# A change to a kernel

A Trainium2 kernel in raw Bass. Each change is traced through the code before it is run; then its result is given, and at the end why.

## The inputs

From the reference program:

~~~python
kernel_name = 'mk_gnn_preln_d4_gnn_r16_e12ce8'
~~~

The reference program's inputs, by name, type and shape:

~~~text
x: float32 [3125, 48]
src: int32 [100000]
dst: int32 [100000]
edge_attr_40: float32 [100000, 40]
edge_weight: float32 [100000]
edge_weight1: float32 [100000, 1]
node_type_119: int32 [3125]
node_vec: float32 [3125]
L0_gnn_Wq: float32 [4, 48, 48]
L0_gnn_gq: float32 [4, 48]
L0_gnn_bq: float32 [4, 48]
L0_gnn_Wk: float32 [4, 48, 48]
L0_gnn_gk: float32 [4, 48]
L0_gnn_bk: float32 [4, 48]
L0_gnn_Wm: float32 [4, 48, 48]
L0_gnn_Wu: float32 [4, 96, 48]
L0_gnn_go: float32 [4, 48]
L0_gnn_bo: float32 [4, 48]
L0_gnn_F1W: float32 [40, 48]
L0_gnn_F1b: float32 [48]
L0_gnn_F2W: float32 [48, 48]
L0_gnn_F2b: float32 [48]
L0_gnn_gn: float32 [48]
L0_gnn_bn: float32 [48]
L0_gnn_emb: float32 [119, 32]
L0_gnn_adapt: float32 [32, 32]
L3_gnn_timestep: float32 [1]
L3_gnn_Wtm: float32 [128, 128]
L3_gnn_btm: float32 [128]
L3_gnn_W_in: float32 [48, 144]
L3_gnn_b_in: float32 [144]
L3_gnn_g_in: float32 [144]
L3_gnn_be_in: float32 [144]
L3_gnn_Wt1: float32 [128, 432]
L3_gnn_bt1: float32 [432]
L3_gnn_Wc1: float32 [144, 432]
L3_gnn_bc1: float32 [432]
L3_gnn_g1: float32 [432]
L3_gnn_be1: float32 [432]
L3_gnn_Wt2: float32 [128, 144]
L3_gnn_bt2: float32 [144]
L3_gnn_Wc2: float32 [432, 144]
L3_gnn_bc2: float32 [144]
L3_gnn_g2: float32 [144]
L3_gnn_be2: float32 [144]
L3_gnn_W_out: float32 [144, 48]
L3_gnn_b_out: float32 [48]
L3_gnn_g_out: float32 [48]
L3_gnn_be_out: float32 [48]
~~~

## The kernel

This version passes the check below. Parts that the changes do not touch are left out, as marked.

~~~python
import math
from contextlib import ExitStack, contextmanager
import numpy as np
import concourse.bass as bass
from concourse import mybir
from concourse.alu_op_type import AluOpType as ALU
ACT = mybir.ActivationFunctionType
F32 = mybir.dt.float32
BF16 = mybir.dt.bfloat16
F8 = mybir.dt.float8e4
I32 = mybir.dt.int32
I16 = mybir.dt.int16
U32 = mybir.dt.uint32
AX = mybir.AxisListType.X
P = 128
N, E, H, RBF, LAYERS, G = 3125, 100000, 48, 40, 4, 32
NB = -(-N // P)
# ... lines 18 to 41 left out
C3, C9, T = 144, 432, 128
# ... lines 43 to 45 left out
    def __init__(self, eng, sem):
        self.eng, self.sem, self.n = eng, sem, 0
    def __call__(self, ins):
        self.n += 1
        ins.then_inc(self.sem, 1)
        self.eng.wait_ge(self.sem, self.n)
class LoopLink:
    def __init__(self, eng, sem, i, per):
        self.eng, self.sem, self.i, self.per, self.n = eng, sem, i, per, 0
    def __call__(self, ins):
        self.n += 1
        ins.then_inc(self.sem, 1)
        self.eng.wait_ge(self.sem, self.i * self.per + self.n)
@contextmanager
def stage(nc, name, *sems):
    handles = [nc.alloc_semaphore(f"{name}_{s}") for s in sems]
    with nc.Block(name) as block:
        yield (block, *handles)
    nc.clear_and_free_semaphores(handles)
    nc.all_engine_barrier()
class Memory:
    def __init__(self, nc, ctx):
        self.nc, self.ctx = nc, ctx
    def sb(self, name, shape, dt=F32):
        return self.ctx.enter_context(self.nc.sbuf_tensor(f"sb_{name}", shape, dt))
def bc(ap, n):
    return ap.unsqueeze(2).to_broadcast([ap.shape[0], ap.shape[1], n])
def high(ap):
    return ap.bitcast(BF16)[:, 1::2] if len(ap.shape) == 2 else ap.bitcast(BF16)[:, :, 1::2]
# ... lines 75 to 94 left out
        def _(pool):
            pool.iota(c["iota"][:], [[1, P]], base=0, channel_multiplier=0, allow_small_or_imprecise_dtypes=True)
            pool.iota(c["part"][:], [[0, 1]], base=0, channel_multiplier=1,
                      allow_small_or_imprecise_dtypes=True).then_inc(made, 1)
# ... lines 99 to 111 left out
    NS = TW // SET
# ... lines 113 to 116 left out
    AHEAD, RANK, SPILL, SRANK, COLDS, PLACE = 2, 3, 4, 5, 6, 7
# ... lines 118 to 140 left out
    tmp = m.sb("bk_tmp", [P, SET, NB])
# ... lines 142 to 149 left out
    place, part = m.sb("bk_place", [P, SET]), m.sb("bk_part", [P, SET])
# ... lines 151 to 156 left out
    h, sq = nodes[:, 0], nodes[:, 1]
    cut, far, wgt = (match[:].rearrange("p r e -> p (r e)").bitcast(F32)[:, TW * i:TW * i + TW] for i in range(3))
    embT = hid[0:G]
    rest = match[:].rearrange("p r e -> p (r e)").bitcast(F32)[:, 0:NB * GT].rearrange("p (b f) -> p b f", f=GT)
# ... lines 161 to 176 left out
            def load(u):
                sp.wait_ge(s_mixed, u - 3)
                sp.dma_start(attrT[:, u % 4, :], a["eaT"][u]).then_inc(s_attr[u % 4], 16)
# ... lines 180 to 430 left out
            def pairs(s):
                dve.wait_ge(s_match, 4 * (s + 1))
                dve.tensor_reduce(within[:, s % 4, :], match[:, s % MR, :].rearrange("p (t e) -> p t e", e=P), AX, ALU.add
                                  ).then_inc(s_within, 1)
# ... lines 435 to 571 left out
def spill_again(nc, c, ps, m, list1, wins, mask1, mask2, trips, ncold, spill_dst, spill_at, got, pos):
# ... lines 573 to 576 left out
    total = m.sb("sp_total", [P, NB, NW])
    upto_c = m.sb("sp_upto_c", [P, NB + 1])
    over = m.sb("sp_over", [P, NB], BF16)
    row = m.sb("sp_row", [P, TW + 1])
# ... lines 581 to 583 left out
    HALF = 13
    halves = [(0, HALF), (HALF, NB)]
# ... lines 586 to 588 left out
        def _(sp):
            sp.dma_start(got[:], list1[0:HOT, :].rearrange("(i p k) w -> p i k w", p=P, k=KT)[:, :, NW, R_CW:REC]
                         ).then_inc(s_got, 16)
        @block.gpsimd
        def _(pool):
            pool.iota(dump[:], [[P, NB]], base=DUMP2, channel_multiplier=1, allow_small_or_imprecise_dtypes=True)
            pool.iota(row[:], [[P, TW + 1]], base=0, channel_multiplier=1,
                      allow_small_or_imprecise_dtypes=True).then_inc(s_iota, 1)
# ... lines 597 to 665 left out
def layer_norm(nc, name, x, out, tmp, gain=None, bias=None, relu=False, eps=1e-5):
# ... lines 667 to 691 left out
            def _(act):
                act.wait_ge(s_var, 1)
                act.sqrt(std[:], var[:]).then_inc(s_std, 1)
# ... lines 695 to 699 left out
        def _(pe):
            for g, bs in enumerate(groups):
                for j, b in enumerate(bs):
                    ins = pe.transpose(ps[0:f, g, P * j:P * j + P], x[:, b, :], c["ident"][:])
                ins.then_inc(turned, 1)
        @block.scalar
        def _(act):
            for g, bs in enumerate(groups):
                act.wait_ge(turned, g + 1)
                n = len(bs) * P
                act.copy(xT[0:f, 4 * P * g:4 * P * g + n], ps[0:f, g, 0:n]).then_inc(copied, 1)
# ... lines 711 to 724 left out
        def _(act):
            for g, bs in enumerate(groups):
                act.wait_ge(summed, g + 1)
                act.copy(out[:, bs[0]:bs[-1] + 1, :],
                         ps[:, g % 8, 0:f * len(bs)].rearrange("p (b f) -> p b f", f=f)).then_inc(copied, 1)
# ... lines 730 to 732 left out
        def _(sp):
            for dst, src in pairs:
                sp.dma_start(dst, src).then_inc(landed, 16)
            sp.wait_ge(landed, 16 * len(pairs))
def node_rows(nc, c, ps, a, layer, h, logm, vec, wqk, wm, wmT, wub, wu, queryp, table, queries, acc, nmax, near, ahead, m):
# ... lines 738 to 741 left out
    W = H1 + KH
# ... lines 743 to 749 left out
    sq = m.sb("nr_sq", [P, 2, 10, H])
# ... lines 751 to 753 left out
    rest = m.sb("nr_rest", [P, 2, 5, W])
# ... lines 755 to 766 left out
    at = lambda v: v[bass.ds(layer, 1)].rearrange("o k f -> (o k) f")
    row = lambda v: v[bass.ds(layer, 1), :].rearrange("o f -> (o f)").partition_broadcast(P)
# ... lines 769 to 869 left out
            def root(i):
                act.wait_ge(s_var, i + 1)
                act.sqrt(var[:, CS[i], :], var[:, CS[i], :]).then_inc(s_std, 1)
# ... lines 873 to 939 left out
def gate_edges(nc, c, ps, m, list1, lists, table0, spill_dst, starts, embp, acc, w1, dead, second, choice):
    list2, spilt, place2, w2 = second
    sel, off, tops, base, wbase = choice
    EARLY, BACK = 12, 8
# ... lines 944 to 1191 left out
def attend(nc, c, ps, m, lists, table, near, hotT_s, hotT_d, queryp, dead, sel, acc, nmax, spill_dst, cold):
# ... lines 1193 to 1197 left out
    RG = [range(k, min(k + 4, KT)) for k in range(0, KT, 4)]
# ... lines 1199 to 1209 left out
    rows = m.sb("at_rows", [3 * KT, 2, P], BF16)
    others, left = m.sb("at_others", [P, 2, 12, P], BF16), m.sb("at_left", [P, 2, 4 * P])
# ... lines 1212 to 1536 left out
    none, src, loc = (m.sb(f"cg_{k}", [P, 1]) for k in ("none", "src", "loc"))
    idx = m.sb("cg_idx", [P, 2], U32)
    got, emb = m.sb("cg_got", [P, 3, GT], BF16), m.sb("cg_emb", [P, 3, G], BF16)
    row, erow = m.sb("cg_row", [P, GT]), m.sb("cg_erow", [P, G])
# ... lines 1541 to 1578 left out
        def _(act):
            for g, ks in enumerate(groups):
                act.wait_ge(s_turned2, g + 1)
                act.copy(hotT2[:, ks[0]:ks[-1] + 1, :],
                         ps[:, 1 + g % 2, 0:P * len(ks)].rearrange("p (k e) -> p k e", e=P), saturate=False).then_inc(s_copied2, 1)
# ... lines 1584 to 1619 left out
def cold_softmax(nc, c, ps, name, m, rows, width, words, table, dots, mask, trips, kind, base, acc, nmax):
# ... lines 1621 to 1623 left out
    KV = KH if dots is not None else H1
    rec = m.sb(f"{name}_rec", [P, width])
    none, at, loc, score, old, shrink = (m.sb(f"{name}_{k}", [P, 1]) for k in (
        "none", "at", "loc", "score", "old", "shrink"))
# ... lines 1628 to 1631 left out
    row, orow = m.sb(f"{name}_row", [P, KV]), m.sb(f"{name}_orow", [P, H1])
# ... lines 1633 to 1637 left out
        def _(sp):
            view = rows.rearrange("(t p) w -> t p w", p=P)
            with sp.Fori(0, trips_of(sp, trips, n_trips)) as i:
                sp.wait_ge(s_step, i * PER + 1)
                sp.dma_start(rec[:], view[bass.ds(sp.snap(i >> bits).with_bounds(min_val=0, max_val=mask.shape[1] - 1), 1)].rearrange("o p w -> (o p) w")).then_inc(s_rec, 16)
# ... lines 1643 to 1662 left out
        def _(act):
            with act.Fori(0, trips_of(act, trips, n_trips)) as i:
                act.wait_ge(s_max, i + 1)
                act.activation(prob[:], ps[:, 0, 0:P], ACT.Exp, bias=ntop[:, 0:1]).then_inc(s_prob, 1)
                act.activation(shrink[:], old[:], ACT.Exp).then_inc(s_prob, 1)
# ... lines 1668 to 1716 left out
    at, loc, score, old, shrink = (m.sb(f"cu_{k}", [P, 1]) for k in ("at", "loc", "score", "old", "shrink"))
    top, ntop = m.sb("cu_top", [P, 1]), m.sb("cu_ntop", [P, 1])
    row, orow = m.sb("cu_row", [P, KH]), m.sb("cu_orow", [P, H1])
# ... lines 1720 to 1798 left out
            def root(i):
                act.wait_ge(s_var, i + 1)
                act.sqrt(var[:, CS[i]], var[:, CS[i]]).then_inc(s_std, 1)
# ... lines 1802 to 1894 left out
def weigh_edges(nc, c, ps, m, lists, table, w1, w1_2, sel, off, nmax, prob, spill_src, far, hotT_next, hot_next):
    RG = [range(k, min(k + 8, NW)) for k in range(0, NW, 8)]
# ... lines 1897 to 1901 left out
    rows = m.sb("we_rows", [3 * KT, 2, P], BF16)
# ... lines 1903 to 1925 left out
        def _(pool):
            for k in range(NW):
                pool.indirect_dma_start(far[:, k].rearrange("p n f -> p (n f)"), None, table,
                                        bass.IndirectOffsetOnAxis(spill_src[:, k:k + 1], 0)).then_inc(s_far, 16)
            pool.wait_ge(s_far, 16 * NW)
# ... lines 1931 to 2012 left out
def gather_sums(nc, c, ps, m, lists, far, hotT, hot, hp, prob, acc):
# ... lines 2014 to 2017 left out
    PB = 10
    VB = (0, 1, 6, 7)
    SL, SV, LAG = hot.shape[1], 6, 4
    val = m.sb("gs_val", [P, SV, 10, 3, H1])
    zero = m.sb("gs_zero", [P, PB * H1], BF16)
    halves = lambda v, n, k: high(val[:, v % SV, 0:n, k, :])
    with stage(nc, "sums1", "zero", "h", "val0", "val1", "rest", "split2", "sum", "out", *[f"src{k}" for k in range(SL)],
# ... lines 2025 to 2028 left out
        loads = lambda j: sum(1 for i in range(2, j) if i % SL == j % SL)
# ... lines 2030 to 2040 left out
        def _(pool):
            for v in range(U):
                n, x = len(TAKE[v % Q]), val[:, v % SV]
                pool.wait_ge(s_rest, v + 1)
                pool.tensor_tensor(x[:, 0:n, 2, :], x[:, 0:n, 1, :], halves(v, n, 1), ALU.subtract).then_inc(s_split2, 1)
        @block.tensor
        def _(pe):
# ... lines 2048 to 2058 left out
            def total(j, q):
# ... lines 2060 to 2063 left out
                for x, k in enumerate(TAKE[q]):
                    at = H1 * (k % PB)
# ... lines 2066 to 2112 left out
BANKS = []
# ... lines 2114 to 2128 left out
def count_buckets(pe, ps, ring, i, s_in, s_used):
    for pc, (lo, hi) in enumerate(PIECES):
        x = NP3 * i + pc
        pe.wait_ge(s_in[x % 4], 32 * (x // 4 + 1))
        for k in range(lo, hi):
            n = BANK_OF[k]
            a, w, at = WIN[k] - BANKS[n][0], WEND[k] - WIN[k], P * (k - lo)
            pe.matmul(ps[:, n, a:a + w], ring[:, x % 4, at:at + P], ring[:, x % 4, PW + at:PW + at + w], start=False,
                      stop=(k == LAST_OF[n])).then_inc(s_used, 1)
def count_edges(nc, c, m, ps, lists, spill_at, C, spare, top):
    ACT_BANKS = 4
    DVE_BANKS = len(BANKS) - ACT_BANKS
    SL, HELD = 3, 23
# ... lines 2142 to 2145 left out
    SLOT = [i % 3 if i < HELD - 2 else (i - HELD) % 2 for i in range(NB)]
# ... lines 2147 to 2153 left out
    with stage(nc, "count", "iota", "none", "made", "spilt", "used", "copied", "copied_v", *[f"in{k}" for k in range(SL)]) as (
# ... lines 2155 to 2163 left out
        def _(pool):
            pool.iota(iota[:], [[1, NP]], base=0, channel_multiplier=0).then_inc(s_iota, 1)
            pool.memset(none[:], 0.0).then_inc(s_none, 1)
        @block.tensor
        def _(pe):
            for i in range(NB):
                pe.wait_ge(s_made, 2 * i + 2)
                src, dst = ring[SLOT[i]][:, 0, :], ring[SLOT[i]][:, 1, :]
                for n, (a, b) in enumerate(BANKS):
# ... lines 2173 to 2182 left out
                    for k in OF_BANK[n]:
                        at, w = WIN[k] - a, WEND[k] - WIN[k]
# ... lines 2185 to 2187 left out
        def _(act):
            for i in range(NB):
                for n, (a, b) in enumerate(BANKS[:ACT_BANKS]):
                    act.wait_ge(s_used, NW * i + LAST_OF[n] + 1)
                    act.activation(C[:, i, a:b], ps[:, n, 0:b - a], ACT.Relu, accum_out=top[:, i, n:n + 1]).then_inc(s_copied, 1)
# ... lines 2193 to 2208 left out
def count_cold(nc, c, m, ps, list1, ncold, trips, C, added):
# ... lines 2210 to 2215 left out
    row = wide[:].bitcast(F32)[:, 0:CAP // P]
    with stage(nc, "count_cold", "iota", "step", "ends", "made", "summed") as (block, s_iota, s_step, s_ends, s_made, s_summed):
        @block.gpsimd
        def _(pool):
            pool.iota(row, [[P, CAP // P]], base=0, channel_multiplier=1, allow_small_or_imprecise_dtypes=True)
            pool.iota(base[:], [[P, 32]], base=0, channel_multiplier=0, allow_small_or_imprecise_dtypes=True)
            pool.iota(iota[:], [[1, NP]], base=0, channel_multiplier=0).then_inc(s_iota, 1)
# ... lines 2223 to 2267 left out
def recount(nc, c, m, ps, lists, list1, spill_at, ncold, trips, C, spare, over_dram, many):
# ... lines 2269 to 2274 left out
    row = wide[:].bitcast(F32)[:, 0:CAP // P]
# ... lines 2276 to 2281 left out
        def _(sp):
            with needed(sp, many):
                rows_of_edges(sp, lists, ring, s_in, s_used)
# ... lines 2285 to 2376 left out
            def _(dve):
                dve.tensor_tensor(out, p, q, ALU.add)
# ... lines 2379 to 2381 left out
        def _(dve):
            link = Link(dve, step)
            divide(link, 1e-8, tmp[:])
            link(dve.tensor_tensor(h[:], h[:], tmp[:], ALU.add))
# ... lines 2386 to 2392 left out
        def _(dve):
            dve.memset(wu[:], 0.0)
# ... lines 2395 to 2412 left out
def second_part(nc, c, ctx, ps, x, h, tmp, lists, list1, list2, w1, w1_2, w2, sel, off, wbase, mask, mask2, trips):
# ... lines 2414 to 2417 left out
    sums = m.sb("sums1", [P, NB, H1])
# ... lines 2419 to 2423 left out
    with ExitStack() as ctx0:
        t = Memory(nc, ctx0)
        tab, rest = t.sb("tab1", [P, NB, H1]), t.sb("tab1_rest", [P, NB, H1])
# ... lines 2427 to 2446 left out
    for name, rows, width, words, msk, kind in (
            ("cold1", list1[COLD:COLD + CAP, :], REC, (R_SRC, R_DST, R_W1), mask[:, 0:TW], (1, 6)),
            ("cold2", list2[COLD2:COLD2 + CAP2, :], 3, (1, 2, 0), mask2, (3, 6))):
# ... lines 2450 to 2472 left out
        def _(act):
            act.wait_ge(step, 4)
            act.activation(tmp[:], tmp[:], ACT.Exp).then_inc(s_exp, 1)
def needed(eng, many):
    return eng.If(eng.value_load(many[0:1, 0:1], min_val=0, max_val=1) > 0)
class Left:
    RING = 5
    SEMS = tuple(f"piece{k}" for k in range(RING)) + ("pieces", "left_added")
    def __init__(self, dram, many):
        self.dram, self.many = dram, many
    def room(self, m, name):
        self.piece = m.sb(f"{name}_piece", [P, self.RING, P], BF16)
    def load(self, sp, *sems):
# ... lines 2486 to 2491 left out
    def products(self, pe, out, rows, *sems, C=None):
        landed, s_pieces, s_added = sems[0:self.RING], *sems[self.RING:]
# ... lines 2494 to 2505 left out
def degrees(nc, c, m, ps, C, dinv, many, again, left, top, x, h, tmp, start):
# ... lines 2507 to 2511 left out
        def _(act):
            act.wait_ge(s_var, 1)
            act.sqrt(var[:], var[:]).then_inc(s_std, 1)
# ... lines 2515 to 2546 left out
    with ExitStack() as ctx, stage(nc, "deg_left", *Left.SEMS) as (block, *sems):
        s_added = sems[-1]
        left.room(Memory(nc, ctx), "deg")
        @block.sync
        def _(sp):
            with needed(sp, many):
                left.load(sp, *sems)
        @block.tensor
        def _(pe):
            with needed(pe, many):
                left.products(pe, ps[:, 5, 0:1], lambda s: c["onesb"][:, 0:1], *sems, C=C)
# ... lines 2558 to 2566 left out
        def _(act):
            act.sqrt(dinv[:], dinv[:]).then_inc(s_root, 1)
        @block.vector
        def _(dve):
            dve.wait_ge(s_root, 1)
            dve.reciprocal(dinv[:], dinv[:])
class Norm:
    SEMS = ("rows", "ready", "normsum", "normstep", "var", "root")
    SUM_AT = (7, 14)
    def __init__(self, c, ps, m, name, y, sq, rows, loads, relu_before=False, relu_after=False, eps=1e-5):
        self.c, self.ps, self.y, self.sq, self.rows, self.loads = c, ps, y, sq, rows, loads
        self.relu_before, self.relu_after, self.eps = relu_before, relu_after, eps
        self.mean, self.var, self.part = (m.sb(f"{name}_{k}", [P, H]) for k in ("mean", "var", "part"))
    def signals(self, *sems):
        self.s_rows, self.s_ready, self.s_sum, self.s_step, self.s_var, self.s_root = sems
    def load(self, sp):
        for n, v in enumerate(self.loads):
            sp.dma_start(self.rows[:, n, :], v).then_inc(self.s_rows, 16)
    def total(self, pe, n):
        v = (self.y, self.sq)[n]
        pe.wait_ge(self.s_ready, n + 1)
        pe.matmul(self.ps[:, 7, 64 * n:64 * n + H], self.c["ones"][:], self.part[:], start=True, stop=False)
        pe.matmul(self.ps[:, 7, 64 * n:64 * n + H], self.c["some"][:], v[:, NB - 1, :], start=False, stop=True
                  ).then_inc(self.s_sum, 1)
    def root(self, act):
        act.wait_ge(self.s_var, 1)
        act.sqrt(self.var[:], self.var[:]).then_inc(self.s_root, 1)
    def sums(self, dve, v):
        dve.tensor_reduce(self.part[:], v[:, 0:NB - 1, :].rearrange("p b f -> p f b"), AX, ALU.add).then_inc(self.s_ready, 1)
    def begin(self, dve):
        self.link = Link(dve, self.s_step)
# ... lines 2598 to 2603 left out
    def centre(self, dve):
        y, sq = self.y, self.sq
# ... lines 2606 to 2609 left out
    def scale(self, dve):
# ... lines 2611 to 2617 left out
    def end(self, dve):
        y = self.y
        self.link(dve.tensor_tensor(y, y, along(self.rows[:, 2, :], NB), ALU.add))
        if self.relu_after:
            self.link(dve.tensor_scalar(y, y, 0.0, None, ALU.max))
class Spread:
    CHUNKS = [range(b, b + 5) for b in range(0, NB, 5)]
    ENDS = [range(0, 5), range(5, 10), range(10, 15), range(15, 20), range(20, 23), range(23, NB)]
    AHEAD = 7
    def __init__(self, nc, c, ps, C, dinv, many, left):
        self.nc, self.c, self.ps, self.C, self.dinv, self.many, self.left = nc, c, ps, C, dinv, many, left
    def __call__(self, name, g, out, start=None, norm=None, more=()):
# ... lines 2630 to 2635 left out
    def run(self, name, g, out, start, norm, more):
        nc, ps, C, parts, scaled, dinv = self.nc, self.ps, self.C, self.parts, self.scaled, self.dinv
        AHEAD, CHUNKS, ENDS = self.AHEAD, self.CHUNKS, self.ENDS
        rows = lambda s: parts[:, s].rearrange("p k f -> p (k f)")
        of = lambda v, bs: v[:, bs[0]:bs[-1] + 1, :]
        part = lambda bs, n: parts[:, bs[0]:bs[-1] + 1, n, :]
        with stage(nc, name, "scaled", "p0", "rest", "p1", "split", "summed", "added", "step", "more", "extra", *Norm.SEMS,
# ... lines 2643 to 2646 left out
            sems = sems[len(Norm.SEMS):]
# ... lines 2648 to 2660 left out
            def _(dve):
                def scale(n):
                    bs = CHUNKS[n]
                    dve.tensor_tensor(of(scaled, bs), of(g, bs), bc(dinv[:, bs[0]:bs[-1] + 1], H), ALU.mult).then_inc(s_scaled, 1)
# ... lines 2665 to 2682 left out
                with needed(dve, self.many):
                    with dve.Fori(0, NB) as d:
                        o = scaled[:, bass.ds(d, 1), :].rearrange("p o f -> p (o f)")
                        dve.wait_ge(sems[Left.RING], d * NB + (NB + Left.RING))
                        for k in range(3):
                            dve.tensor_tensor(o, o, ps[:, 7, H * k:H * k + H], ALU.add).then_inc(s_more, 1)
                            dve.wait_ge(s_more, d * 3 + (k + 1))
                        dve.sem_inc(sems[-1], 1)
                link = Link(dve, s_step)
                if norm is not None:
                    norm.begin(dve)
                for n, bs in enumerate(ENDS):
                    for d in bs:
                        dve.wait_ge(s_summed, d + 1)
                        dve.tensor_reduce(out[:, d, :], ps[:, d % AHEAD, 0:3 * H].rearrange("p (k f) -> p f k", f=H), AX, ALU.add
                                          ).then_inc(s_added, 1)
                    dve.wait_ge(s_added, bs[-1] + 1)
                    o = of(out, bs)
                    link(dve.tensor_tensor(o, o, of(scaled, bs), ALU.add))
                    link(dve.tensor_tensor(o, o, bc(dinv[:, bs[0]:bs[-1] + 1], H), ALU.mult))
                    if start is not None:
                        link(dve.scalar_tensor_tensor(o, o, 0.2, of(start, bs), ALU.mult, ALU.add))
                    if norm is not None:
                        if n == 0:
                            norm.centre(dve)
                        if n == 1:
                            norm.sums(dve, norm.sq)
                        if n == 2:
                            norm.scale(dve)
                        if n == 3:
                            norm.end(dve)
            @block.tensor
            def _(pe):
                with needed(pe, self.many):
                    pe.wait_ge(s_split, len(CHUNKS))
                    self.left.products(pe, ps[:, 7, 0:3 * H], rows, *sems)
                def product(s, d):
                    return pe.matmul(ps[:, d % AHEAD, 0:3 * H], C[:, s, P * d:P * d + P], rows(s), start=(s == 0), stop=(s == NB - 1))
                for n, bs in enumerate(CHUNKS):
                    pe.wait_ge(s_split, n + 1)
                    for d in range(AHEAD):
                        for s in bs:
                            ins = product(s, d)
                        if s == NB - 1:
                            ins.then_inc(s_summed, 1)
                for d in range(AHEAD, NB):
                    if norm is not None and d in norm.SUM_AT:
                        norm.total(pe, norm.SUM_AT.index(d))
                    pe.wait_ge(s_added, d - AHEAD + 1)
                    for s in range(NB):
                        ins = product(s, d)
                    ins.then_inc(s_summed, 1)
            @block.sync
            def _(sp):
                if norm is not None:
                    norm.load(sp)
                for dst, src in more:
                    sp.dma_start(dst, src).then_inc(s_extra, 16)
                with needed(sp, self.many):
# ... lines 2742 to 2747 stand in the diff
    parts = m.sb("steps_parts", [P, 2, NB, 3, H], BF16)
    scaled = m.sb("steps_scaled", [P, 2, NB, H])
    rest = spare[:, 0:10, :].rearrange("p (i b) f -> p i b f", i=2)
    left.room(m, "steps")
    of = lambda v, bs: v[:, bs[0]:bs[-1] + 1, :]
    part = lambda t, bs, n: parts[:, t % 2, bs[0]:bs[-1] + 1, n, :]
    LS = len(Left.SEMS)
    with stage(nc, "steps", "scaled", "rest", "upper", "last", "summed", "added", "step", "more",
               *[f"{k}_{t}" for t in range(count) for k in Left.SEMS]) as (
            block, s_scaled, s_rest, s_upper, s_last, s_summed, s_added, s_step, s_more, *sems):
        of_step = [sems[LS * t:LS * t + LS] for t in range(count)]
        @block.scalar
        def _(act):
            for t in range(count):
                for n, bs in enumerate(GROUPS):
                    x = NG * t + n
                    act.wait_ge(s_scaled, x + 1)
                    if t >= 2:
                        act.wait_ge(s_summed, NB * (t - 1))
                    act.copy(part(t, bs, 0), high(of(scaled[:, t % 2], bs))).then_inc(s_upper, 1)
                    act.wait_ge(s_rest, x + 1)
                    act.copy(part(t, bs, 1), high(rest[:, x % 2, 0:len(bs), :])).then_inc(s_upper, 1)
        @block.vector
        def _(dve):
            link = Link(dve, s_step)
            def split_rows(t, n):
                x, bs = NG * t + n, GROUPS[n]
                o, r = of(scaled[:, t % 2], bs), rest[:, x % 2, 0:len(bs), :]
                dve.tensor_tensor(o, of(h, bs), bc(dinv[:, bs[0]:bs[-1] + 1], H), ALU.mult).then_inc(s_scaled, 1)
                dve.wait_ge(s_scaled, x + 1)
                if x >= 2:
                    dve.wait_ge(s_upper, 2 * (x - 1))
                dve.tensor_tensor(r, o, high(o), ALU.subtract).then_inc(s_rest, 1)
                dve.wait_ge(s_rest, x + 1)
                if t >= 2:
                    dve.wait_ge(s_summed, NB * (t - 1))
                dve.tensor_tensor(part(t, bs, 2), r, high(r), ALU.subtract).then_inc(s_last, 1)
            def rarely(t):
                with needed(dve, many):
                    with dve.Fori(0, NB) as d:
                        o = scaled[:, t % 2, bass.ds(d, 1), :].rearrange("p o f -> p (o f)")
                        dve.wait_ge(of_step[t][Left.RING], d * NB + (NB + Left.RING))
                        for k in range(3):
                            dve.tensor_tensor(o, o, ps[:, 7, H * k:H * k + H], ALU.add).then_inc(s_more, 1)
                            dve.wait_ge(s_more, d * 3 + (3 * NB * t + k + 1))
                        dve.sem_inc(of_step[t][-1], 1)
            def end(t, n):
                bs = GROUPS[n]
                for d in bs:
                    y = NB * t + d
                    dve.wait_ge(s_summed, y + 1)
                    dve.tensor_reduce(h[:, d, :], ps[:, y % AHEAD, 0:3 * H].rearrange("p (k f) -> p f k", f=H), AX, ALU.add
                                      ).then_inc(s_added, 1)
                dve.wait_ge(s_added, NB * t + bs[-1] + 1)
                o = of(h, bs)
                link(dve.tensor_tensor(o, o, of(scaled[:, t % 2], bs), ALU.add))
# ... lines 2804 to 2816 left out
        def _(pe):
            def rows(t):
                return lambda s: parts[:, t % 2, s].rearrange("p k f -> p (k f)")
            def product(t, s, d):
                return pe.matmul(ps[:, (NB * t + d) % AHEAD, 0:3 * H], C[:, s, P * d:P * d + P], rows(t)(s), start=(s == 0),
                                 stop=(s == NB - 1))
            def split_is(t, n):
                pe.wait_ge(s_last, NG * t + n + 1)
                pe.wait_ge(s_upper, 2 * (NG * t + n + 1))
# ... lines 2826 to 2849 left out
        def _(sp):
            for t in range(count):
                with needed(sp, many):
                    left.load(sp, *of_step[t])
# ... lines 2854 to 2860 left out
        def _(dve):
            dve.tensor_tensor(x[:], x[:], h[:], ALU.add)
def batch_norm(nc, c, ps, name, y, sq, gain, bias, before, relu_before=False, relu_after=False, eps=1e-5):
    with ExitStack() as ctx:
        m = Memory(nc, ctx)
        mean, var, part = (m.sb(f"{name}_{k}", [P, H]) for k in ("mean", "var", "part"))
        with stage(nc, name, "step", "ready", "summed", "root") as (block, step, s_ready, s_summed, s_root):
            @block.tensor
            def _(pe):
                for n, v in enumerate((y, sq)):
                    pe.wait_ge(s_ready, n + 1)
                    pe.matmul(ps[:, n, 0:H], c["ones"][:], part[:], start=True, stop=False)
                    pe.matmul(ps[:, n, 0:H], c["some"][:], v[:, NB - 1, :], start=False, stop=True).then_inc(s_summed, 1)
# ... lines 2874 to 2896 left out
            def _(act):
                act.wait_ge(step, 5 + relu_before)
                act.sqrt(var[:], var[:]).then_inc(s_root, 1)
class Wide:
    def __init__(self, m, a, te1, spare, memory):
        self.a, self.te1 = a, te1
        self.w1 = [m.sb("wide_w1", [FC, 2, MC]), memory[0:FC, NP:NP + 2 * MC].rearrange("p (i f) -> p i f", i=2)]
        self.w2 = [v[0:MC + 1, at:at + C3] for v, at in ((spare, 1024), (memory, NP + 256))]
        self.cols = [m.sb(f"wide_cols_{i}", [MC, 3]) for i in range(2)]
    def pairs(self, j):
        now, k = slice(j * MC, (j + 1) * MC), j % 2
        return ([(self.w1[k][:, i, :], self.a["Wc1"][FC * i:FC * i + FC, now]) for i in range(2)] + [(self.w2[k][0:MC, :], self.a["Wc2"][now, :])]
                + [(self.cols[k][:, n:n + 1], v[now].rearrange("(p o) -> p o", o=1))
                   for n, v in enumerate([self.te1, self.a["g1"], self.a["be1"]])])
def wide_layer(nc, c, m, ps, y, memory, z, wide, spare, eps=1e-5):
    PER, J = 2, C9 // MC
    groups = [range(b, min(b + PER, NB)) for b in range(0, NB, PER)]
    sums = [range(b, min(b + 3, NB)) for b in range(0, NB, 3)]
    G_, S_ = len(groups), len(sums)
# ... lines 2916 to 2920 left out
    total, less, var, squares = small[:, 0:G_], small[:, G_:G_ + 1], small[:, G_ + 1:G_ + 2], small[:, G_ + 2:G_ + 4]
    factors = m.sb("wl_factors", [MC, MC + 1])
    with stage(nc, "wide_layer", "w0", "w1", "turned", "copied", "mixed", "relu", "step", "mean", "squared", "var", "root", "fold",
# ... lines 2924 to 2928 left out
        def _(sp):
            for j in range(1, J):
                if j >= 2:
                    sp.wait_ge(s_added, S_ * (j - 1))
                for dst, src in wide.pairs(j):
                    sp.dma_start(dst, src).then_inc(s_w[j % 2], 16)
# ... lines 2935 to 2980 left out
        def _(act):
# ... lines 2982 to 2988 left out
            def relu(x):
                j, g = divmod(x, G_)
                n, at = len(groups[g]) * P, groups[g][0] * P
# ... lines 2992 to 3025 left out
        def _(dve):
            link = Link(dve, s_step)
            dve.memset(ones, 1.0).then_inc(s_ones, 1)
            for j in range(J):
# ... lines 3030 to 3044 left out
                for q, bs in enumerate(sums):
# ... lines 3046 to 3050 left out
                    else:
                        dve.tensor_tensor(o if j + 1 < J else y[:, bs[0]:bs[-1] + 1, :], o, p, ALU.add).then_inc(s_added, 1)
def stream(nc, c, ps, name, x, w, out, spare):
# ... lines 3054 to 3056 left out
    xT = spare[0:K, 0:2 * k * per * P].rearrange("p (h i n) -> p h i n", h=2, i=k)
    with stage(nc, name, "turned", "copied", "summed", "out") as (block, s_turned, s_copied, s_summed, s_out):
        @block.tensor
        def _(pe):
# ... lines 3061 to 3068 left out
            def products(g):
# ... lines 3070 to 3076 left out
                ins.then_inc(s_summed, 1)
            for g in range(len(groups) + 1):
                if g < len(groups):
                    turn_in(g)
                if g:
                    products(g - 1)
        @block.scalar
        def _(act):
            for g, bs in enumerate(groups):
                n = len(bs) * P
                if g >= 2:
                    act.wait_ge(s_summed, g - 1)
                for i in range(k):
                    act.wait_ge(s_turned, g * k + i + 1)
                    act.copy(xT[:, g % 2, i, 0:n], ps[0:K, 2 * (g % 2) + i, 0:n]).then_inc(s_copied, 1)
        @block.vector
        def _(dve):
            for g, bs in enumerate(groups):
                dve.wait_ge(s_summed, g + 1)
                o = out[:, bs[0]:bs[-1] + 1, :]
                p = ps[:, 4 + g % 2, 0:f * len(bs)].rearrange("p (b f) -> p b f", f=f)
                dve.tensor_copy(o, p).then_inc(s_out, 1)
def fourth_part(nc, c, m, ps, a, x, h, tmp, wide, spread):
    kept = nc.dram_tensor("kept", [P, NB, H], F32).ap()
    te = nc.dram_tensor("time_rows", [1, C9 + C3], F32).ap()
    spare = x[:].rearrange("p b f -> p (b f)")
    behind = wide[:, 2 * NB * H:3 * NB * H]
    rows = [behind[:, 3 * H * i:3 * H * i + 3 * H].rearrange("p (k f) -> p k f", k=3) for i in range(2)]
    w_in = behind[0:H, 6 * H:6 * H + C3].rearrange("p (k f) -> p k f", k=1)
    w_out = behind[0:FC, 6 * H:8 * H].rearrange("p (k f) -> p k f", k=2)
    columns = lambda v, j: v[:, :, bass.ds(j * H, H)]
    part = lambda v, j: v[bass.ds(j * H, H)].partition_broadcast(P)
    halves = lambda sb, dram: [(sb[:, i, :], dram[FC * i:FC * i + FC]) for i in range(2)]
    def loads(j, names):
# ... lines 3111 to 3119 stand in the diff
    send(nc, "load3", [(kept, x[:]), (w_in[:, 0, :], a["W_in"])])
    y = m.sb("wide", [P, NB, C3])
    of_in = [a["b_in"], a["g_in"], a["be_in"]]
    of_2 = [te2, a["g2"], a["be2"]]
    of_out = [a["b_out"], a["g_out"], a["be_out"]]
# ... lines 3125 to 3143 stand in the diff
    norm("bn_out", 0, tmp[:], h[:], relu_after=True)
    with stage(nc, "res3") as (block,):
        @block.vector
        def _(dve):
            dve.tensor_tensor(x[:], x[:], tmp[:], ALU.add)
def time_rows(nc, ps, a, te):
    with ExitStack() as ctx:
        m = Memory(nc, ctx)
        ang, turns, k, freq = (m.sb(f"time_{n}", [T, 1]) for n in ("ang", "turns", "k", "freq"))
        bias = m.sb("time_bias", [T, 1])
        wtm, wt = m.sb("time_wtm", [T, T]), m.sb("time_wt", [T, C9 + C3])
        bt, cb = m.sb("time_bt", [1, C9 + C3]), m.sb("time_cb", [1, C9 + C3])
        flat = lambda v: v.rearrange("(o f) -> o f", o=1)
        send(nc, "load_time", [(ang[:], a["timestep"].partition_broadcast(T)), (freq[:], a["freqs"]), (wtm[:], a["Wtm"]),
                               (wt[:, 0:C9], a["Wt1"]), (wt[:, C9:], a["Wt2"]),
                               (bias[:], a["btm"].rearrange("(p o) -> p o", o=1)),
                               (bt[:, 0:C9], flat(a["bt1"])), (bt[:, C9:], flat(a["bt2"])),
                               (cb[:, 0:C9], flat(a["bc1"])), (cb[:, C9:], flat(a["bc2"]))])
        with stage(nc, "time", "step", "sin", "mixed", "relu", "rows") as (block, step, s_sin, s_mixed, s_relu, s_rows):
            R = 12582912.0
            PI2 = (6.28125, float(np.float32(2 * math.pi - 6.28125)),
                   2 * math.pi - 6.28125 - float(np.float32(2 * math.pi - 6.28125)))
            @block.vector
            def _(dve):
                link = Link(dve, step)
                link(dve.tensor_tensor(ang[:], ang[:], freq[:], ALU.mult))
                link(dve.tensor_scalar(turns[:], ang[:], 0.5 / math.pi, None, ALU.mult))
                link(dve.tensor_scalar(turns[T // 2:, :], turns[T // 2:, :], 0.25, None, ALU.add))
                link(dve.tensor_scalar(k[:], turns[:], R, None, ALU.add))
                link(dve.tensor_scalar(k[:], k[:], -R, None, ALU.add))
                for part in PI2:
                    link(dve.scalar_tensor_tensor(ang[:], k[:], -part, ang[:], ALU.mult, ALU.add))
# ... lines 3176 to 3182 left out
                link(dve.tensor_tensor(bt[:, C9:], bt[:, C9:], ps[0:1, 2, 0:C3], ALU.add))
                link(dve.scalar_tensor_tensor(bt[:], bt[:], 0.0, cb[:], ALU.max, ALU.add))
            @block.scalar
            def _(act):
                act.wait_ge(step, 10)
                act.activation(turns[:], ang[:], ACT.Sin).then_inc(s_sin, 1)
            @block.tensor
            def _(pe):
# ... lines 3191 to 3194 left out
                pe.matmul(ps[0:1, 2, 0:C3], ang[:], wt[:, C9:], start=True, stop=True).then_inc(s_rows, 1)
        send(nc, "time_out", [(te, bt[:])])
def network(nc, m, ps, a, o):
# ... lines 3198 to 3200 left out
    lists = {"hot_s": nc.dram_tensor("rows_src", [NB, P, KT * P], F8).ap(),
             "hotT_s": nc.dram_tensor("rows_src_t", [NB, P, KT * P], F8).ap(),
             "hot_d": nc.dram_tensor("rows_dst", [NB + 1, P, NW * P], F8).ap(),
             "hotT_d": nc.dram_tensor("rows_dst_t", [NB + 1, P, NW * P], F8).ap(),
             "attr": nc.dram_tensor("attr", [NB, P, KT * RBF], F32).ap()}
    table0 = nc.dram_tensor("table0", [NP, 3 * GT], BF16).ap()
    embs = nc.dram_tensor("embs", [NP, 3 * G], BF16).ap()
    over_dram = nc.dram_tensor("counts_left", [NB, P, NP], BF16).ap()
    x = m.sb("nodes_x", [P, NB, H])
    nodes = m.sb("nodes", [P, 3, NB, H])
    h, tmp = nodes[:, 0], nodes[:, 1]
# ... lines 3212 to 3225 left out
        mult, logm = k.sb("mult", [P, NB]), k.sb("logm", [P, NB])
# ... lines 3227 to 3249 left out
    dinv = m.sb("dinv", [P, NB])
    many = m.sb("many", [P, 1], I32)
    left = Left(over_dram, many)
    C = m.sb("C", [P, NB, NP], BF16)
# ... lines 3254 to 3261 left out
    spread = Spread(nc, c, ps, C, dinv, many, left)
# ... lines 3263 to 3267 left out
        def _(sp):
            sp.dma_start(o["y"], x[:]).then_inc(out_done, 16)
            sp.wait_ge(out_done, 16)
# ... lines 3271 to 3314 left out
~~~

## The check

Each version is built for the chip and then run in the instruction-level simulator with its race detector on. The run must end, and the outputs must be finite and agree with the reference within bounds. A version can fail by a data race, a semaphore race, a deadlock, NaN or inf, wrong values, a read of memory that it has not written, or a refusal by the build. The simulator fills memory that was never written with NaN and refuses most reads of bytes that still belong to an earlier tile.

## Change 1, to the kernel above

~~~diff
--- before.py
+++ after.py
@@ -2742,6 +2742,169 @@
                     self.left.load(sp, *sems)
                 if more:
                     sp.wait_ge(s_extra, 16 * len(more))
+class Columns:
+    GROUPS = [range(0, 5), range(5, 10), range(10, 14), range(14, 19), range(19, 24), range(24, NB)]
+    AHEAD, EARLY, SUM_AT = 7, 4, (7, 11)
+    def __init__(self, nc, ps, C, dinv, many, left, y, rows, other_scaled, other_parts):
+        self.nc, self.ps, self.C, self.dinv, self.many, self.left, self.y = nc, ps, C, dinv, many, left, y
+        self.rows, self.other_scaled, self.other_parts = rows, other_scaled, other_parts
+    def __call__(self, name, norms, loads, late=()):
+        with ExitStack() as ctx:
+            m = Memory(self.nc, ctx)
+            self.parts = m.sb(f"{name}_parts", [P, NB + 1, 3, H], BF16)
+            self.scaled = (m.sb(f"{name}_scaled", [P, NB, H]), self.other_scaled)
+            self.left.room(m, name)
+            self.run(name, norms(m), loads, late)
+    def row(self, t, s):
+        if t % 2 == 0:
+            return self.parts[:, s]
+        for (a, b), v in zip(((0, 14), (14, 24)), self.other_parts):
+            if a <= s < b:
+                return v[:, s - a]
+        return self.parts[:, NB]
+    def part(self, t, bs, n):
+        a, b = bs[0], bs[-1] + 1
+        if t % 2 == 0:
+            return self.parts[:, a:b, n, :]
+        if a == NB - 1:
+            return self.parts[:, NB:NB + 1, n, :]
+        at, v = (0, self.other_parts[0]) if b <= 14 else (14, self.other_parts[1])
+        return v[:, a - at:b - at, n, :]
+    def run(self, name, norms, loads, late):
+        nc, ps, C, dinv, many, left, y = self.nc, self.ps, self.C, self.dinv, self.many, self.left, self.y
+        GROUPS, AHEAD, EARLY, NG = self.GROUPS, self.AHEAD, self.EARLY, len(self.GROUPS)
+        COUNT, LS, NS = C3 // H, len(Left.SEMS), len(Norm.SEMS)
+        scaled = lambda t, bs: self.scaled[t % 2][:, bs[0]:bs[-1] + 1, :]
+        of = lambda t, bs: y[:, bs[0]:bs[-1] + 1, H * t:H * t + H]
+        with stage(nc, name, "scaled", "rest", "upper", "last", "summed", "added", "step", "more", "extra", "late",
+                   *[f"{k}_{t}" for t in norms for k in Norm.SEMS], *[f"{k}_{t}" for t in range(COUNT) for k in Left.SEMS]) as (
+                block, s_scaled, s_rest, s_upper, s_last, s_summed, s_added, s_step, s_more, s_extra, s_late, *sems):
+            for n, v in enumerate(norms.values()):
+                v.signals(*sems[NS * n:NS * n + NS])
+            sems = sems[NS * len(norms):]
+            of_left = [sems[LS * t:LS * t + LS] for t in range(COUNT)]
+            @block.scalar
+            def _(act):
+                def split_rows(t):
+                    for n, bs in enumerate(GROUPS):
+                        x = NG * t + n
+                        act.wait_ge(s_scaled, x + 1)
+                        if t >= 2:
+                            act.wait_ge(s_summed, NB * (t - 1))
+                        act.copy(self.part(t, bs, 0), high(scaled(t, bs))).then_inc(s_upper, 1)
+                        act.wait_ge(s_rest, x + 1)
+                        act.copy(self.part(t, bs, 1), high(of(t, bs))).then_inc(s_upper, 1)
+                split_rows(0)
+                for t in range(COUNT):
+                    if t in norms:
+                        norms[t].root(act)
+                    if t + 1 < COUNT:
+                        split_rows(t + 1)
+            @block.vector
+            def _(dve):
+                link = Link(dve, s_step)
+                def split_rows(t, n):
+                    x, bs = NG * t + n, GROUPS[n]
+                    o, r = scaled(t, bs), of(t, bs)
+                    dve.tensor_tensor(o, r, bc(dinv[:, bs[0]:bs[-1] + 1], H), ALU.mult).then_inc(s_scaled, 1)
+                    dve.wait_ge(s_scaled, x + 1)
+                    dve.tensor_tensor(r, o, high(o), ALU.subtract).then_inc(s_rest, 1)
+                    dve.wait_ge(s_rest, x + 1)
+                    if t >= 2:
+                        dve.wait_ge(s_summed, NB * (t - 1))
+                    dve.tensor_tensor(self.part(t, bs, 2), r, high(r), ALU.subtract).then_inc(s_last, 1)
+                def rarely(t):
+                    with needed(dve, many):
+                        with dve.Fori(0, NB) as d:
+                            o = self.scaled[t % 2][:, bass.ds(d, 1), :].rearrange("p o f -> p (o f)")
+                            dve.wait_ge(of_left[t][Left.RING], d * NB + (NB + Left.RING))
+                            for k in range(3):
+                                dve.tensor_tensor(o, o, ps[:, 7, H * k:H * k + H], ALU.add).then_inc(s_more, 1)
+                                dve.wait_ge(s_more, d * 3 + (3 * NB * t + k + 1))
+                            dve.sem_inc(of_left[t][-1], 1)
+                def end(t, n):
+                    bs = GROUPS[n]
+                    for d in bs:
+                        x = NB * t + d
+                        dve.wait_ge(s_summed, x + 1)
+                        dve.tensor_reduce(y[:, d, H * t:H * t + H], ps[:, x % AHEAD, 0:3 * H].rearrange("p (k f) -> p f k", f=H), AX,
+                                          ALU.add).then_inc(s_added, 1)
+                    dve.wait_ge(s_added, NB * t + bs[-1] + 1)
+                    o = of(t, bs)
+                    link(dve.tensor_tensor(o, o, scaled(t, bs), ALU.add))
+                    link(dve.tensor_tensor(o, o, bc(dinv[:, bs[0]:bs[-1] + 1], H), ALU.mult))
+                for n in range(NG):
+                    split_rows(0, n)
+                for t in range(COUNT):
+                    norm = norms.get(t)
+                    dve.wait_ge(s_last, NG * (t + 1))
+                    dve.wait_ge(s_upper, 2 * NG * (t + 1))
+                    rarely(t)
+                    if norm:
+                        norm.begin(dve)
+                    for n in range(NG):
+                        end(t, n)
+                        if norm and n == 0:
+                            norm.centre(dve)
+                            norm.sums(dve, norm.sq)
+                        if norm and n == 2:
+                            norm.scale(dve)
+                            norm.end(dve)
+                        if t + 1 < COUNT and n >= 2:
+                            for k in ((0, 1), (2, 3), (4,), (5,))[n - 2]:
+                                split_rows(t + 1, k)
+            @block.tensor
+            def _(pe):
+                def rows(t):
+                    return lambda s: self.row(t, s).rearrange("p k f -> p (k f)")
+                def product(t, s, d):
+                    return pe.matmul(ps[:, (NB * t + d) % AHEAD, 0:3 * H], C[:, s, P * d:P * d + P], rows(t)(s), start=(s == 0),
+                                     stop=(s == NB - 1))
+                def split_is(t, n):
+                    pe.wait_ge(s_last, NG * t + n + 1)
+                    pe.wait_ge(s_upper, 2 * (NG * t + n + 1))
+                for t in range(COUNT):
+                    for d in range(AHEAD):
+                        if t:
+                            pe.wait_ge(s_added, NB * t + d - AHEAD + 1)
+                        for n in range(EARLY):
+                            if d == 0:
+                                split_is(t, n)
+                            for s in GROUPS[n]:
+                                product(t, s, d)
+                    for n in range(EARLY, NG):
+                        split_is(t, n)
+                        for d in range(AHEAD):
+                            for s in GROUPS[n]:
+                                ins = product(t, s, d)
+                            if n == NG - 1:
+                                ins.then_inc(s_summed, 1)
+                    with needed(pe, many):
+                        left.products(pe, ps[:, 7, 0:3 * H], rows(t), *of_left[t])
+                    for d in range(AHEAD, NB):
+                        if t in norms and d in self.SUM_AT:
+                            norms[t].total(pe, self.SUM_AT.index(d))
+                        pe.wait_ge(s_added, NB * t + d - AHEAD + 1)
+                        for s in range(NB):
+                            ins = product(t, s, d)
+                        ins.then_inc(s_summed, 1)
+            @block.sync
+            def _(sp):
+                for v in norms.values():
+                    v.load(sp)
+                for dst, src in loads:
+                    sp.dma_start(dst, src).then_inc(s_extra, 16)
+                for t in range(COUNT):
+                    if t == COUNT - 1 and late:
+                        sp.wait_ge(s_added, NB * t)
+                        for dst, src in late:
+                            sp.dma_start(dst, src).then_inc(s_late, 16)
+                    with needed(sp, many):
+                        left.load(sp, *of_left[t])
+                if loads:
+                    sp.wait_ge(s_extra, 16 * len(loads))
+                if late:
+                    sp.wait_ge(s_late, 16 * len(late))
 def steps(nc, m, ps, C, dinv, many, left, h, spare, start, count):
     GROUPS = Spread.ENDS
     NG, AHEAD, EARLY = len(GROUPS), Spread.AHEAD, 4
@@ -3111,9 +3274,8 @@
         return [part(v, j) for v in names]
     def norm(name, i, y, sq, **relus):
         batch_norm(nc, c, ps, name, y, sq, rows[i][:, 1, :], rows[i][:, 2, :], before=rows[i][:, 0, :], **relus)
-    def beside(ctx, name, i, j, names, **relus):
-        return Norm(c, ps, Memory(nc, ctx), f"{name}{j}", columns(y[:], j), tmp[:], rows[i], loads(j, names), **relus)
-    time_rows(nc, ps, a, te)
+    def beside(m, name, i, j, names, **relus):
+        return Norm(c, ps, m, f"{name}{j}", columns(y[:], j), tmp[:], rows[i], loads(j, names), **relus)
     te1, te2 = te[0, 0:C9], te[0, C9:]
     weights = Wide(m, a, te1, spare, wide)
     layer_norm(nc, "ln3", x[:], h[:], tmp[:], relu=True)
@@ -3125,19 +3287,16 @@
     spread("conv_in", h[:], tmp[:], more=[(rows[0][:, n, :], v) for n, v in enumerate(loads(0, of_in))])
     stream(nc, c, ps, "in_w", tmp[:], w_in[:], y[:], spare)
     norm("bn_in", 0, columns(y[:], 0), tmp[:], relu_after=True)
-    for j in range(C3 // H):
-        with ExitStack() as ctx:
-            following = beside(ctx, "bn_in", (j + 1) % 2, j + 1, of_in, relu_after=True) if j + 1 < C3 // H else None
-            spread(f"conv1_{j}", columns(y[:], j), columns(y[:], j), norm=following, more=weights.pairs(0) if following is None else ())
+    of_rows = lambda v, n: v.bitcast(BF16).rearrange("p (s k f) -> p s k f", s=n, k=3)
+    spreads = Columns(nc, ps, spread.C, spread.dinv, spread.many, spread.left, y, rows, h,
+                      (of_rows(spare[:, 0:14 * 3 * H // 2], 14), of_rows(behind[:, 6 * H + C3:6 * H + C3 + 10 * 3 * H // 2], 10)))
+    spreads("conv1", lambda m: {t: beside(m, "bn_in", (t + 1) % 2, t + 1, of_in, relu_after=True) for t in range(2)}, weights.pairs(0))
     with ExitStack() as ctx:
         t = Memory(nc, ctx)
         z = t.sb("mixed", [P, NB, C3])
         wide_layer(nc, c, t, ps, y[:], wide, z[:], weights, spare)
-    for j in range(C3 // H):
-        with ExitStack() as ctx:
-            done = beside(ctx, "bn2", (j + 1) % 2, j - 1, of_2, relu_before=True) if j else None
-            last = [(rows[0][:, n, :], v) for n, v in enumerate(loads(j, of_2))] + halves(w_out, a["W_out"]) if j == 2 else []
-            spread(f"conv2_{j}", columns(y[:], j), columns(y[:], j), norm=done, more=last)
+    spreads("conv2", lambda m: {t: beside(m, "bn2", (t + 1) % 2, t - 1, of_2, relu_before=True) for t in (1, 2)}, halves(w_out, a["W_out"]),
+            [(rows[0][:, n, :], v) for n, v in enumerate(loads(2, of_2))])
     norm("bn2", 0, columns(y[:], 2), tmp[:], relu_before=True)
     stream(nc, c, ps, "out_w", y[:], w_out[:], h[:], spare)
     spread("conv_out", h[:], tmp[:], more=[(rows[0][:, n, :], v) for n, v in enumerate(loads(0, of_out))] + [(x[:], kept)])
~~~

### Trace

1. The diff, hunk by hunk.
 - Hunk 1 adds `class Columns`. It owns parts, scaled and left tiles, a new stage with per-step `Norm` and `Left` semaphores, PSUM banks 0 to 6 for sums, and bank 7 for norm totals and left-over products.
 - Hunk 2, in `fourth_part`: `beside` now takes a `Memory`, and the line `time_rows(nc, ps, a, te)` is deleted.
 - Hunk 3: the conv1 and conv2 loops over `spread` become two `spreads(...)` calls. Odd steps keep parts in `spare` and `behind`, and scaled rows in `h`. conv2 reloads `rows[0]` through `late`.

2. Sizes. `NB` is 25 and `H` is 48. Own parts take 26·3·48·2 = 7488 B, scaled 4800 B, the left room 5·128·2 = 1280 B and two norms 2·3·192 = 1152 B. `Spread` also made parts and scaled tiles, on lines left out, so growth looks small and the total cannot be formed. Semaphores: 10 + 2·6 + 3·7 = 43, below the 256 on the core, of which some are reserved.

3. Do the odd parts overlap anything live?
 - `spare[:, 0:14 * 3 * H // 2]` is words 0..1008. `weights.pairs(0)` writes `w2[0]` from word 1024 of spare, so the two are disjoint.
 - `behind` words 432..1152 lie within 1200. `rows` use 0..288, and `w_in` and `w_out` use 288..432.
 - `wide_layer` touches the `memory[..NP..]` weights only after conv1's stage has ended.
 - `x` went out to `kept` before, and `h` is not needed between `conv_in` and `out_w`.
 Source rows 0..13, 14..23 and 24 map to the first view, the second view and `parts[:, NB]`. `GROUPS` breaks at 14 and 24, so each `part` slice stays in one view.

4. PSUM reuse. Step t=1, d=0 uses bank 25 % 7 = 4, last used by x=18. The wait is `NB * t + d - AHEAD + 1` = 19, which is exactly that reduction. At d=6 the bank is 31 % 7 = 3, last x=24, wait 25. For t=2, d=0 the bank is 50 % 7 = 1, last x=43, wait 44. Each is closed by `s_added`. Sums open together occupy seven different banks, so no start flag clears another's bits.

5. Can the tensor engine wait forever at t=1? The early part needs splits 0 to 3 of t=1. `split_rows(1, 0..1)` follows end(0,2), and splits 2 and 3 follow end(0,3). end(0,3) needs d=18 of t=0, which the tensor queue issued earlier. Split 4 follows end(0,4), split 5 follows end(0,5), and neither depends on t=1 products. No cycle arises.

6. Norm order. `total(0)` at d=7 needs the first ready signal; `begin`'s body is left out, but that class passes in `Spread` with begin, centre and sums in this order. `norm.sums(dve, norm.sq)` runs after end(t,0), which needs d=0..4, all signalled before d=7. `total(1)` at d=11 waits for it; before that d=7..10 need `s_added` up to NB·t + 4, and end(t,0) gives NB·t + 5. end(t,2) needs d=13, after that total. `scale` needs the root, and the scalar queue reaches `norms[t].root(act)` before `split_rows(t + 1)`, whose rows come only after `norm.end`. This closes for t=0,1 in conv1 and t=1,2 in conv2.

7. Buffer reuse. For t=2 the own parts of t=0 are rewritten: scalar and vector wait `s_summed` ≥ 25, the last product of t=0. `r = of(t, bs)` overwrites y's column with the residual; end(t) writes it only after `s_last` ≥ 6(t+1) and `s_upper` ≥ 12(t+1), so all its readers have finished.

8. `late`: `rows[0]` serves conv2's norm of t=1, which ends after end(1,2). The sync queue waits `s_added` ≥ 50, reached after end(1,5) on the same vector queue, and `link` has waited for the norm's instructions by then. No race.

9. Bank 7: in t=1 `left.products` follows `split_is(1, 5)`, which follows the earlier norm's last read. The two norm totals are separated by their own ready waits. Closed.

10. The deleted line. `te = nc.dram_tensor("time_rows", [1, C9 + C3], F32).ap()` is local to `fourth_part`. Who writes it? `time_rows` ends with `send(nc, "time_out", [(te, bt[:])])`, and its only printed call was `time_rows(nc, ps, a, te)`. The whole body of `fourth_part` is printed once the hunks are counted in, and no added line calls it again or has `te` as a destination. Could an earlier left-out call fill it? The name `te` does not exist outside this function, and the tensor is created on its second line, so an earlier caller cannot hold it.

11. Who reads it? `te1, te2 = te[0, 0:C9], te[0, C9:]` remain. `Wide.pairs` loads `self.te1` into `cols[k][:, 0:1]`; `weights.pairs(0)` is passed as conv1's `loads`, issued by `sp.dma_start(dst, src).then_inc(s_extra, 16)` at the start of the stage, unconditionally. Later `of_2 = [te2, ...]` feeds conv2's norm rows and the late loads. Thus the first such DMA copies MC values out of DRAM that nothing has written. They are NaN by the simulator's fill, and the code adds them as the time bias in the wide layer and in `bn2`.

12. Forecast. The scheduling, slots and banks of `Columns` close on the printed waits. The certain fault on every schedule is the unwritten `time_rows` tensor, met at conv1's load of `te1`. It should show as a read of never-written memory; if that DMA is let through, the same bytes would surface as NaN shortly after.

Verdict before the run: it reads memory that it has not written, or goes out of bounds (chance of passing: 4 in 100).

### Result

The version produced NaN or inf.

~~~text
NonfiniteError: time_rows has 108 nan elements, 100%
~~~

## Trying a fix

Steps 10 and 11 found it: the message's `time_rows` is the DRAM tensor `te`, left unwritten by the deleted call. Its 108 elements fit one `te1` slice of MC values, likely 432 / 4, in `weights.pairs(0)`. The repair must fill `te` before conv1's loads.

~~~diff
--- before.py
+++ after.py
@@ -3277,4 +3277,5 @@
     def beside(m, name, i, j, names, **relus):
         return Norm(c, ps, m, f"{name}{j}", columns(y[:], j), tmp[:], rows[i], loads(j, names), **relus)
+    time_rows(nc, ps, a, te)
     te1, te2 = te[0, 0:C9], te[0, C9:]
     weights = Wide(m, a, te1, spare, wide)
~~~

The restored call fills all 576 elements of `te`; `send` waits for that DMA before any reader of `te1` or `te2`. Its SBUF tiles and semaphores are released before `Wide` and `Columns` allocate theirs, as in the passing kernel, so little space risk arises. The run stopped at conv1's load, so `Columns` itself is still largely unproven; its printed waits, PSUM banks and buffer reuse close when recounted, which leaves only a modest risk from left-out lines. Chance of passing: 90 in 100.

The patched version passed the check.

The run confirms that the restored call fills `te` before its readers, and that `Columns` passes with it in the simulator; the patched version was not run on a chip. The patch cures the fault and gives up only the deletion of a line that the code needs. "The run stopped at conv1's load" is a likely reading, not a shown fact: the message names the tensor, not the instruction. No other printed place needs the same mending.

## Why change 1 failed

The rule comes from the code and from the check's statement that memory never written is filled with NaN: memory that the kernel itself allocates, here a DRAM tensor, needs a write that lands before its first read. Before the change, `time_rows(nc, ps, a, te)` gave that, since its closing `send` waits for the DMA. A chip is harmed too: `te1` and `te2` would hold whatever HBM held, perhaps finite and wrong (not run).

The trace in hindsight. Step 12 is false on the first symptom: "It should show as a read of never-written memory"; the run reported NaN, the step's stated fallback, so the verdict names the wrong kind of failure as well. The message names the tensor read from, so it does not show that the DMA was let through. Step 10 is false in "The name `te` does not exist outside this function": `time_rows` has a parameter `te`; its point holds, since the tensor itself is created inside `fourth_part`. Step 8 is inexact in "reached after end(1,5)": the last reduction inside `end(1, 5)` already brings `s_added` to 50, before that call's two linked instructions; its point holds, since the norm has ended after `end(1, 2)`. Step 6 rested on the left-out bodies of `begin`, `centre` and `scale`. The patched version, which contains all of `Columns`, settles those schedule doubts in the simulator only.

To carry over. When a diff deletes a call, list the memory that the call wrote and look for another write that lands before each remaining read, here those through `te1` and `te2`.
